# Reordered per-step work on the vector and tensor engines: the pre-FFN norm's sum over h2, and the x2 transposes relative to the second expert layer

A Trainium2 kernel in raw Bass, reviewed for correctness before it was run.

## The reference

~~~python
import numpy as np
import jax
import jax.numpy as jnp
def _softmax(x, axis=-1):
    return jax.nn.softmax(x, axis=axis)
def _gelu(x):
    return jax.nn.gelu(x, approximate=True)
def _silu(x):
    return jax.nn.silu(x)
def _sigmoid(x):
    return jax.nn.sigmoid(x)
def _layernorm(x, axis=-1, eps=1e-05):
    m = jnp.mean(x, axis=axis, keepdims=True)
    v = jnp.var(x, axis=axis, keepdims=True)
    return (x - m) / jnp.sqrt(v + eps)
def _scatter_add(tgt, idx, src, axis=0):
    return tgt.at[idx].add(src)
def _segment_sum(src, seg, n):
    return jax.ops.segment_sum(src, seg, n)
kernel_name = 'mk_vit_tower_d1_tok_img256_r4_f80869'
def setup_inputs(seed: int=0):
    np.random.seed(seed)
    _w = jnp.asarray
    def _rec_inputs():
        import jax
        import jax.numpy as jnp
        _rk = jax.random.key(seed)
        x = 7.22013e-05 + 1.00017 * jax.random.normal(jax.random.fold_in(_rk, 1), (16, 1, 224, 224), jnp.float32)
        return x
    x = _rec_inputs()
    def _L0_tok_setup():
        import jax, jax.numpy as jnp
        import numpy as np
        P = 8
        C = 1
        D = 64
        key = jax.random.key(seed)
        k1, k2, k3 = jax.random.split(key, 3)
        x = jax.random.normal(k1, (128, C, 64, 64), dtype=jnp.float32)
        patch_dim = P * P * C
        bound = 1.0 / np.sqrt(patch_dim)
        W = jax.random.uniform(k2, (D, patch_dim), dtype=jnp.float32, minval=-bound, maxval=bound)
        b = jax.random.uniform(k3, (D,), dtype=jnp.float32, minval=-bound, maxval=bound)
        return {'x': x, 'W': W, 'b': b}
    _L0_tok_all = _L0_tok_setup()
    _L0_tok_in = {k: v for k, v in _L0_tok_all.items() if k in ('W', 'b')}
    del _L0_tok_all
    def _L0_attn_setup():
        import jax, jax.numpy as jnp
        import numpy as np
        SEQ, BATCH, IN, HID = (512, 64, 64, 64)
        key = jax.random.key(seed)
        k1, k2, k3, k4, k5 = jax.random.split(key, 5)
        s = 1.0 / np.sqrt(HID)
        return {'x_in': jax.random.normal(k1, (SEQ, BATCH, IN), dtype=jnp.float32), 'W_ih': jax.random.uniform(k2, (HID, IN), jnp.float32, -s, s), 'W_hh': jax.random.uniform(k3, (HID, HID), jnp.float32, -s, s), 'b_ih': jax.random.uniform(k4, (HID,), jnp.float32, -s, s), 'b_hh': jax.random.uniform(k5, (HID,), jnp.float32, -s, s)}
    _L0_attn_all = _L0_attn_setup()
    _L0_attn_in = {k: v for k, v in _L0_attn_all.items() if k in ('W_ih', 'W_hh', 'b_ih', 'b_hh')}
    del _L0_attn_all
    def _L0_ffn_setup():
        import jax, jax.numpy as jnp
        import numpy as np
        B, S, H, F, E, K = (8, 1024, 64, 128, 16, 2)
        EPS = 1e-05
        key = jax.random.key(seed)
        ks = jax.random.split(key, 9)
        sc = 0.02
        return {'x': jax.random.normal(ks[0], (B, S, H), dtype=jnp.float32), 'gate_w': jax.random.normal(ks[1], (H, E), dtype=jnp.float32) * sc, 'gate_b': jnp.zeros((E,), dtype=jnp.float32), 'w1': jax.random.normal(ks[2], (E, H, F), dtype=jnp.float32) * sc, 'b1': jnp.zeros((E, F), dtype=jnp.float32), 'w2': jax.random.normal(ks[3], (E, F, H), dtype=jnp.float32) * sc, 'b2': jnp.zeros((E, H), dtype=jnp.float32), 'gamma': jnp.ones((H,), dtype=jnp.float32), 'beta': jnp.zeros((H,), dtype=jnp.float32)}
    _L0_ffn_all = _L0_ffn_setup()
    _L0_ffn_in = {k: v for k, v in _L0_ffn_all.items() if k in ('gate_w', 'gate_b', 'w1', 'b1', 'w2', 'b2', 'gamma', 'beta')}
    del _L0_ffn_all
    return {'x': x, 'L0_tok_W': _L0_tok_in['W'], 'L0_tok_b': _L0_tok_in['b'], 'L0_attn_W_ih': _L0_attn_in['W_ih'], 'L0_attn_W_hh': _L0_attn_in['W_hh'], 'L0_attn_b_ih': _L0_attn_in['b_ih'], 'L0_attn_b_hh': _L0_attn_in['b_hh'], 'L0_ffn_gate_w': _L0_ffn_in['gate_w'], 'L0_ffn_gate_b': _L0_ffn_in['gate_b'], 'L0_ffn_w1': _L0_ffn_in['w1'], 'L0_ffn_b1': _L0_ffn_in['b1'], 'L0_ffn_w2': _L0_ffn_in['w2'], 'L0_ffn_b2': _L0_ffn_in['b2'], 'L0_ffn_gamma': _L0_ffn_in['gamma'], 'L0_ffn_beta': _L0_ffn_in['beta']}
def reference(x, L0_tok_W, L0_tok_b, L0_attn_W_ih, L0_attn_W_hh, L0_attn_b_ih, L0_attn_b_hh, L0_ffn_gate_w, L0_ffn_gate_b, L0_ffn_w1, L0_ffn_b1, L0_ffn_w2, L0_ffn_b2, L0_ffn_gamma, L0_ffn_beta):
    import jax
    import jax.numpy as jnp
    def _L0_tok_ref(x, W, b):
        import jax, jax.numpy as jnp
        import numpy as np
        P = 8
        C = 1
        D = 64
        B, c, h, w = x.shape
        p = P
        xp = x.reshape(B, c, h // p, p, w // p, p)
        xp = jnp.transpose(xp, (0, 2, 4, 3, 5, 1))
        xp = xp.reshape(B, h // p * (w // p), p * p * c)
        return jnp.einsum('bnk,dk->bnd', xp, W) + b
    def _L0_attn_ref(x_in, W_ih, W_hh, b_ih, b_hh):
        import jax, jax.numpy as jnp
        import numpy as np
        SEQ, BATCH, IN, HID = (512, 64, 64, 64)
        xp = jnp.einsum('tbi,hi->tbh', x_in, W_ih) + b_ih + b_hh
        h0 = jnp.zeros((x_in.shape[1], W_hh.shape[0]), dtype=x_in.dtype)
        def step(h, xp_t):
            h_new = jnp.tanh(xp_t + h @ W_hh.T)
            return (h_new, h_new)
        _, hiddens = jax.lax.scan(step, h0, xp)
        return hiddens
    def _L0_ffn_ref(x, gate_w, gate_b, w1, b1, w2, b2, gamma, beta):
        import jax, jax.numpy as jnp
        import numpy as np
        B, S, H, F, E, K = (8, 1024, 64, 128, 16, 2)
        EPS = 1e-05
        gate_logits = x @ gate_w + gate_b
        topk_vals, topk_idx = jax.lax.top_k(gate_logits, K)
        topk_w = jax.nn.softmax(topk_vals, axis=-1)
        h = jax.nn.relu(jnp.einsum('bsh,ehf->bsef', x, w1) + b1)
        expert_out = jnp.einsum('bsef,efh->bseh', h, w2) + b2
        sel = jnp.take_along_axis(expert_out, topk_idx[:, :, :, None], axis=2)
        moe = jnp.sum(topk_w[..., None] * sel, axis=2)
        y = x + moe
        mu = jnp.mean(y, axis=-1, keepdims=True)
        var = jnp.var(y, axis=-1, keepdims=True)
        return (y - mu) / jnp.sqrt(var + EPS) * gamma + beta
    h = _L0_tok_ref(x, L0_tok_W, L0_tok_b)
    h = h + _L0_attn_ref(_layernorm(h, axis=-1), L0_attn_W_ih, L0_attn_W_hh, L0_attn_b_ih, L0_attn_b_hh)
    h = h + _L0_ffn_ref(_layernorm(h, axis=-1), L0_ffn_gate_w, L0_ffn_gate_b, L0_ffn_w1, L0_ffn_b1, L0_ffn_w2, L0_ffn_b2, L0_ffn_gamma, L0_ffn_beta)
    return h
_drawn_inputs = setup_inputs
def setup_inputs(seed=0):
    import zlib
    import numpy as np
    out = dict(_drawn_inputs(seed))
    spreads = {'L0_ffn_gate_b': (0.0, 0.1),
     'L0_ffn_b1': (0.0, 0.8),
     'L0_ffn_b2': (0.0, 0.1),
     'L0_ffn_gamma': (1.0, 0.2),
     'L0_ffn_beta': (0.0, 0.1)}
    factors = {'L0_ffn_w1': 6.298, 'L0_ffn_w2': 4.721}
    for name, (base, spread) in spreads.items():
        noise = np.random.default_rng([zlib.crc32(name.encode()), seed]).standard_normal(out[name].shape)
        drawn = base * np.exp(spread * noise) if base else spread * noise
        out[name] = jnp.asarray(drawn.astype(out[name].dtype))
    for name, factor in factors.items():
        out[name] = (out[name] * factor).astype(out[name].dtype)
    return out
~~~

## The kernel before

This version passed the check below.

~~~python
import concourse.bass as bass
from concourse import mybir
from contextlib import ExitStack
def vit_tower_kernel(nc, x_in, tok_w, tok_b, w_ih, w_hh, b_ih, b_hh, gate_w, gate_b,
                     w1, b1, w2, b2, gamma, beta, out):
    f32 = mybir.dt.float32
    f32r = mybir.dt.float32r
    i32 = mybir.dt.int32
    ALU = mybir.AluOpType
    ACT = mybir.ActivationFunctionType
    X = mybir.AxisListType.X
    D = w_ih.shape[0]
    STEPS = out.shape[0]
    P = out.shape[1]
    TILES = out.shape[2]
    TOK = P * TILES
    HALF = TOK // 2
    E = w1.shape[1]
    Q = E // 2
    F = w1.shape[2]
    K_IN = tok_w.shape[0]
    PAIRS = (TILES + 1) // 2
    EVEN = 2 * PAIRS
    FIRST = P * PAIRS
    REST = TOK - FIRST
    EPS = 1e-5
    FAR = -1.0e30
    RING = 4
    LANES = 3
    PARTS = 2
    assert 2 * D == 128 and F == 128 and FIRST <= 512 and HALF <= 512 and EVEN * D <= 512
    assert Q % RING == 0 and (STEPS - 4) % 2 == 0
    gates_dram = nc.dram_tensor("gates_dram", (STEPS, E, EVEN * P), f32)
    h2_dram = nc.dram_tensor("h2_dram", (STEPS, P, TILES, D), f32)
    ctx = ExitStack()
    with ctx:
        def sb(name, shape, dt=f32):
            return ctx.enter_context(nc.sbuf_tensor(name, shape, dt))
        def ps(name, banks):
            return ctx.enter_context(nc.psum_tensor(name, [128, 512 * banks], f32))
        def sem(name):
            return ctx.enter_context(nc.semaphore(name))
        tokw = sb("tokw", [K_IN + 1, D])
        wih = sb("wih", [2 * D, 2 * D])
        whh = sb("whh", [2 * D, 2 * D])
        rbias = sb("rbias", [2 * D, 2])
        rb = sb("rb", [2 * D, 1])
        w1f = sb("w1f", [2 * D, E, F])
        w1hi = sb("w1hi", [2 * D, E, F], f32r)
        w1lo = sb("w1lo", [2 * D, E, F], f32r)
        gwf = sb("gwf", [2 * D, E])
        gwhl = sb("gwhl", [2 * D, 2 * E], f32r)
        b1c = sb("b1c", [F, E])
        w2s = sb("w2s", [F, E, D])
        b2c = sb("b2c", [2 * D, Q])
        gbias = sb("gbias", [P, E])
        gam = sb("gam", [P, D])
        bet = sb("bet", [P, D])
        ident = sb("ident", [128, 128])
        rank_i = sb("rank_i", [P, E], i32)
        rank = sb("rank", [P, E])
        nhalf = sb("nhalf", [P, TILES])
        total = sb("total", [P, LANES, TILES])
        cen = sb("cen", [P, LANES, TILES, D])
        sq = sb("sq", [P, LANES, TILES, D])
        sumsq = sb("sumsq", [P, LANES, TILES])
        var = sb("var", [P, LANES, TILES])
        inv_std = sb("inv_std", [P, LANES, TILES])
        xcur = sb("xcur", [K_IN + 1, TOK])
        h1 = [sb(f"h1_{i}", [P, TILES, D]) for i in range(2)]
        xn1 = sb("xn1", [P, EVEN, D])
        xn1t = sb("xn1t", [2 * D, FIRST])
        hid = sb("hid", [2 * D, FIRST])
        h2 = sb("h2", [P, TILES, D])
        x2 = sb("x2", [P, TILES, D])
        x2hl = sb("x2hl", [P, TILES, 2, D], f32r)
        xt = [sb(f"xt{i}", [2 * D, TOK], f32r) for i in range(2)]
        lg = sb("lg", [P, TILES, E])
        hit = sb("hit", [P, TILES, E])
        best = [sb(f"best{i}", [P, TILES, E]) for i in range(2)]
        tv = sb("tv", [P, 9, TILES])
        gates = sb("gates", [P, EVEN, E])
        gt = sb("gt", [2 * E, FIRST])
        spread = [sb(f"spread{i}", [2 * D, Q, TOK]) for i in range(2)]
        hexp = [sb(f"hexp{i}", [F, TOK]) for i in range(RING)]
        prod = [sb(f"prod{i}", [2 * D, TOK]) for i in range(RING)]
        acc = [sb(f"acc{i}", [2 * D, TOK]) for i in range(2)]
        y = sb("y", [P, TILES, D])
        h2c = sb("h2c", [P, TILES, D])
        h2b = sb("h2b", [P, TILES, D])
        yn = sb("yn", [P, TILES, D])
        yo = sb("yo", [P, TILES, D])
        pZ = [ps(f"pZ{i}", 2) for i in range(2)]
        pO = ps("pO", 2)
        pA = ps("pA", 1)
        pB = ps("pB", 1)
        class Chain:
            def __init__(self, name, stages):
                self.sem, self.stages = sem(name), stages.split()
            def wait(self, eng, step, stage):
                eng.wait_ge(self.sem, step * len(self.stages) + self.stages.index(stage) + 1)
        EMBED = Chain("embed_stage", "h1 sum center rstd norm turned xn1t")
        MIX = Chain("mix_stage", "pre hid hid_turned h2 sum center rstd x2 hi lo turned_a turned_b xt_a xt_b")
        GATE = Chain("gate_stage", "logits hi_part biased max1 hit1 ranked1 first1 best1 without "
                                   "max2 hit2 ranked2 first2 best2 diff exp den p1 p2 g1 g2 gates turned gt")
        CLOSE = Chain("close_stage", "turned y_even y sum center rstd norm gamma out")
        NORM = Chain("norm_stage", "square sumsq var")
        FILL = 3
        embed_loaded = sem("embed_weights_loaded")
        cell_loaded = sem("cell_and_gate_weights_loaded")
        experts_loaded = sem("expert_weights_loaded")
        xload = sem("x_loaded")
        consts = sem("constants_set")
        rb_set = sem("rb_set")
        rank_set = sem("rank_set")
        gw_split = sem("gate_w_split")
        w1_split = sem("w1_split")
        h1_kept = sem("h1_kept")
        h2_stored = sem("h2_stored")
        h2_loaded = sem("h2_loaded")
        h2b_set = sem("h2b_set")
        gt_stored = sem("gates_stored")
        spread_in = [sem(f"spread_loaded_{i}") for i in range(PARTS)]
        z_ready = sem("z_ready")
        h_ready = sem("h_ready")
        y_ready = sem("y_ready")
        p_ready = sem("product_ready")
        summed = sem("product_summed")
        stored = sem("out_stored")
        def halves(tensor):
            return tensor[:, :].rearrange("p (b c) -> p b c", b=2)[:, :, 0:HALF]
        def tiles_of(bank):
            return bank[0:P, 0:TILES * D].rearrange("p (i d) -> p i d", d=D)
        def lanes_of(embed=False, mix=False, close=False):
            return slice(0 if embed else 1 if mix else 2, 3 if close else 2 if mix else 1)
        def over_d(ap):
            return ap.unsqueeze(2).to_broadcast([P, TILES, D])
        def over_e(ap):
            return ap.unsqueeze(2).to_broadcast([P, TILES, E])
        def over_tiles(ap, n):
            return ap.unsqueeze(1).to_broadcast([P, TILES, n])
        def known(value, bound):
            return isinstance(value, int) and value < bound
        def run(eng, body):
            body(-2, 0, mix=True, embed=True)
            body(-1, 1, gate=True, mix=True, embed=True)
            body(0, 0, experts=True, gate=True, mix=True, embed=True)
            with eng.Fori(0, (STEPS - 4) // 2) as i:
                t = 2 * i + 1
                body(t, 1, experts=True, gate=True, mix=True, embed=True, close=True)
                body(t + 1, 0, experts=True, gate=True, mix=True, embed=True, close=True)
            body(STEPS - 3, 1, experts=True, gate=True, mix=True, close=True)
            body(STEPS - 2, 0, experts=True, gate=True, close=True)
            body(STEPS - 1, 1, experts=True, close=True)
        block = ctx.enter_context(nc.Block())
        embed_loads = [(tokw[0:K_IN, :], tok_w), (tokw[K_IN:K_IN + 1, :], tok_b.unsqueeze(0))]
        cell_loads, expert_loads = [], []
        for k in range(2):
            rows = slice(k * D, (k + 1) * D)
            cell_loads += [(wih[rows, rows], w_ih), (whh[rows, rows], w_hh),
                           (rbias[rows, 0:1], b_ih.unsqueeze(1)), (rbias[rows, 1:2], b_hh.unsqueeze(1)),
                           (gwf[rows, :], gate_w)]
            expert_loads += [(w1f[rows, :, :], w1)]
        cell_loads += [(gbias[:, :], gate_b.partition_broadcast(P))]
        expert_loads += [(b1c[:, :], b1), (w2s[:, :, :], w2), (b2c[:, :], b2),
                         (gam[:, :], gamma.partition_broadcast(P)), (bet[:, :], beta.partition_broadcast(P))]
        CELL_LOADED = 16 * len(cell_loads)
        EXPERTS_LOADED = 16 * len(expert_loads)
        fills = [(xcur[K_IN:K_IN + 1, :], 1.0), (wih[:, :], 0.0), (whh[:, :], 0.0), (ident[:, :], 0.0),
                 (xn1[:, :, :], 0.0), (nhalf[:, :], -0.5), (hid[:, :], 0.0), (gates[:, :, :], 0.0)]
        ONES_SET, ZEROS_SET, RANK_SET, IDENT_SET = 1, 3, len(fills) + 1, len(fills) + 2
        @block.sync
        def _(sp):
            def load_x(s):
                if not known(s, 1):
                    EMBED.wait(sp, s - 1, "h1")
                sp.dma_start(xcur[0:K_IN, :], x_in[:, bass.ds(s * TOK, TOK)]).then_inc(xload, 16)
            def keep_h2(s):
                MIX.wait(sp, s, "h2")
                sp.dma_start(h2_dram[bass.ds(s, 1), :, :, :].rearrange("s p i d -> (s p) i d"),
                             h2[:, :, :]).then_inc(h2_stored, 16)
            def fetch_h2(s):
                sp.wait_ge(h2_stored, 16 * s + 16)
                if not known(s, 1):
                    sp.wait_ge(h2b_set, s)
                sp.dma_start(h2c[:, :, :], h2_dram[bass.ds(s, 1), :, :, :].rearrange("s p i d -> (s p) i d"))\
                    .then_inc(h2_loaded, 16)
            def spread_gates(s, par):
                GATE.wait(sp, s, "gt")
                rows = gates_dram[bass.ds(s, 1), :, :].rearrange("s e (i c) -> (s e) i c", i=PAIRS)
                for k in range(2):
                    n = TILES // 2 + 1 - k
                    sp.dma_start(rows[:, 0:n, k * P:(k + 1) * P],
                                 gt[k * E:(k + 1) * E, 0:n * P].rearrange("e (i p) -> e i p", p=P))\
                        .then_inc(gt_stored, 16)
                sp.wait_ge(gt_stored, 32 * s + 32)
                if not known(s, 2):
                    sp.wait_ge(p_ready, (s - 1) * 2 * Q)
                for part in range(PARTS):
                    for k in range(2):
                        q0, n = part * (Q // PARTS), Q // PARTS
                        src = gates_dram[bass.ds(s, 1), :, 0:TOK].rearrange("s (q k) n -> k s q n", k=2)[k]
                        sp.dma_start(spread[par][k * D:(k + 1) * D, q0:q0 + n, :],
                                     src[:, q0:q0 + n, :].to_broadcast([D, n, TOK])).then_inc(spread_in[part], 16)
            def store(s):
                CLOSE.wait(sp, s, "out")
                sp.dma_start(out[bass.ds(s, 1), :, :, :].rearrange("s p i d -> (s p) i d"), yo[:, :, :])\
                    .then_inc(stored, 16)
            def body(t, par, experts=False, gate=False, mix=False, embed=False, close=False):
                if embed:
                    load_x(t + 3)
                if known(t, -1):
                    for dst, src in expert_loads:
                        sp.dma_start(dst, src).then_inc(experts_loaded, 16)
                if close:
                    fetch_h2(t - 1)
                if mix:
                    keep_h2(t + 2)
                if gate:
                    spread_gates(t + 1, 1 - par)
                if close:
                    store(t - 1)
            load_x(0)
            for dst, src in embed_loads:
                sp.dma_start(dst, src).then_inc(embed_loaded, 16)
            sp.wait_ge(consts, ZEROS_SET)
            for dst, src in cell_loads:
                sp.dma_start(dst, src).then_inc(cell_loaded, 16)
            run(sp, body)
            fetch_h2(STEPS - 1)
            store(STEPS - 1)
            sp.wait_ge(stored, 16 * STEPS)
        @block.gpsimd
        def _(pool):
            for k, (dst, value) in enumerate(fills):
                if k:
                    pool.wait_ge(consts, k)
                nc.gpsimd.memset(dst, value).then_inc(consts, 1)
            pool.wait_ge(consts, len(fills))
            nc.gpsimd.iota(rank_i[:, :], pattern=[[-1, E]], base=E, channel_multiplier=0).then_inc(consts, 1)
            pool.wait_ge(consts, RANK_SET)
            nc.gpsimd.affine_select(out=ident[:, :], in_=ident[:, :], compare_op=ALU.not_equal, fill=1.0,
                                    base=0, pattern=[[-1, 128]], channel_multiplier=1).then_inc(consts, 1)
            def rstd(chain, n, lane):
                NORM.wait(pool, n, "var")
                nc.gpsimd.tensor_tensor(inv_std[:, lane, :], var[:, lane, :], nhalf[:, :], ALU.pow)\
                    .then_inc(chain.sem, 1)
            def add(step, q, par):
                n = step * Q + q
                pool.wait_ge(p_ready, 2 * n + 2)
                if q == 0:
                    MIX.wait(pool, step, "xt_b")
                    sofar = xt[par][:, :].bitcast(f32)
                else:
                    pool.wait_ge(summed, n)
                    sofar = acc[par][:, :]
                nc.gpsimd.tensor_tensor(acc[par][:, :], sofar, prod[q % RING][:, :], ALU.add).then_inc(summed, 1)
            def add_beta(s):
                pool.wait_ge(experts_loaded, EXPERTS_LOADED)
                pool.wait_ge(h2_loaded, 16 * s + 16)
                if not known(s, 1):
                    CLOSE.wait(pool, s - 1, "out")
                nc.gpsimd.tensor_tensor(h2b[:, :, :], h2c[:, :, :], over_tiles(bet[:, :], D), ALU.add)\
                    .then_inc(h2b_set, 1)
            def body(t, par, experts=False, gate=False, mix=False, embed=False, close=False):
                for u in range(E):
                    if experts and u % 2 == 1:
                        if u > 1:
                            add(t, u // 2 - 1, par)
                        elif not known(t, 1):
                            add(t - 1, Q - 1, 1 - par)
                    if close and u == 2:
                        add_beta(t - 1)
                    if embed and u == 11:
                        rstd(EMBED, t + FILL, 0)
                    if mix and u == 12:
                        rstd(MIX, t + FILL, 1)
                    if close and u == 13:
                        rstd(CLOSE, t + FILL, 2)
            rstd(EMBED, 0, 0)
            run(pool, body)
            add(STEPS - 1, Q - 1, (STEPS - 1) % 2)
            add_beta(STEPS - 1)
            rstd(CLOSE, STEPS + FILL, 2)
        @block.scalar
        def _(act):
            def keep_h1(s, par):
                EMBED.wait(act, s, "h1")
                if not known(s, 2):
                    MIX.wait(act, s - 2, "h2")
                nc.scalar.activation(h1[par][:, :, :], tiles_of(pB), ACT.Copy).then_inc(h1_kept, 1)
            def keep_xt(s, par):
                MIX.wait(act, s, "turned_b")
                if not known(s, 2):
                    act.wait_ge(summed, (s - 2) * Q + 1)
                nc.scalar.activation(xt[par][:, 0:FIRST], pA[:, 0:FIRST], ACT.Copy).then_inc(MIX.sem, 1)
                nc.scalar.activation(xt[par][:, FIRST:TOK], pB[:, 0:REST], ACT.Copy).then_inc(MIX.sem, 1)
            def square(lanes):
                nc.scalar.activation(sq[:, lanes, :, :], cen[:, lanes, :, :], ACT.Square).then_inc(NORM.sem, 1)
            def keep_xn1t(s):
                EMBED.wait(act, s, "turned")
                if not known(s, 1):
                    MIX.wait(act, s - 1, "pre")
                nc.scalar.activation(xn1t[:, :], pB[:, 0:FIRST], ACT.Copy).then_inc(EMBED.sem, 1)
            def body(t, par, experts=False, gate=False, mix=False, embed=False, close=False):
                for u in range(E):
                    if experts:
                        n = t * E + u
                        act.wait_ge(z_ready, n + 1)
                        if not known(n, RING):
                            act.wait_ge(y_ready, t * E + 2 * (u // 2) - RING + 2)
                        nc.scalar.activation(hexp[u % RING][:, :].rearrange("p (b c) -> p b c", b=2),
                                             halves(pZ[u % 2]), ACT.Relu, bias=b1c[:, u:u + 1])\
                            .then_inc(h_ready, 1)
                    if gate and u == 1:
                        keep_xt(t + 1, 1 - par)
                    if embed and u == 5:
                        keep_h1(t + 3, 1 - par)
                    if mix and u == 2:
                        MIX.wait(act, t + 2, "pre")
                        nc.scalar.activation(hid[:, :], pA[:, 0:FIRST], ACT.Tanh, bias=rb[:, 0:1])\
                            .then_inc(MIX.sem, 1)
                    if gate and u == 6:
                        GATE.wait(act, t + 1, "diff")
                        nc.scalar.activation(tv[:, 5, :], tv[:, 4, :], ACT.Exp).then_inc(GATE.sem, 1)
                    if gate and u == 10:
                        GATE.wait(act, t + 1, "turned")
                        if not known(t, 0):
                            act.wait_ge(gt_stored, 32 * t + 32)
                        nc.scalar.activation(gt[:, :], pB[0:2 * E, 0:FIRST], ACT.Copy).then_inc(GATE.sem, 1)
                    if u == 11 and (mix or close):
                        if embed:
                            EMBED.wait(act, t + 3, "center")
                        if mix:
                            MIX.wait(act, t + 2, "center")
                        if close:
                            CLOSE.wait(act, t - 1, "center")
                        square(lanes_of(embed, mix, close))
                    if known(t, 0) and gate and u == 12:
                        act.wait_ge(experts_loaded, EXPERTS_LOADED)
                        nc.scalar.activation(w1hi[:, :, :], w1f[:, :, :], ACT.Copy).then_inc(w1_split, 1)
                    if embed and u == 15:
                        keep_xn1t(t + 3)
                    if mix and u == 15:
                        MIX.wait(act, t + 2, "x2")
                        nc.scalar.activation(x2hl[:, :, 0, :], x2[:, :, :], ACT.Copy).then_inc(MIX.sem, 1)
            keep_h1(0, 0)
            EMBED.wait(act, 0, "center")
            square(lanes_of(embed=True))
            keep_xn1t(0)
            act.wait_ge(cell_loaded, CELL_LOADED)
            nc.scalar.activation(gwhl[:, 0:E], gwf[:, :], ACT.Copy).then_inc(gw_split, 1)
            act.wait_ge(rb_set, 1)
            run(act, body)
            CLOSE.wait(act, STEPS - 1, "center")
            square(lanes_of(close=True))
        @block.vector
        def _(dve):
            def norm_sum(chain, s, lane, src):
                nc.vector.tensor_reduce(total[:, lane, :], src, X, ALU.add).then_inc(chain.sem, 1)
            def norm_center(chain, s, lane, src):
                chain.wait(dve, s, "sum")
                nc.vector.scalar_tensor_tensor(out=cen[:, lane, :, :], in0=over_d(total[:, lane, :]), scalar=-1.0 / D,
                                               in1=src, op0=ALU.mult, op1=ALU.add).then_inc(chain.sem, 1)
            def norm_var(n, lanes):
                NORM.wait(dve, n, "square")
                nc.vector.tensor_reduce(sumsq[:, lanes, :], sq[:, lanes, :, :], X, ALU.add).then_inc(NORM.sem, 1)
                NORM.wait(dve, n, "sumsq")
                nc.vector.tensor_scalar(var[:, lanes, :], sumsq[:, lanes, :], 1.0 / D, EPS, ALU.mult, ALU.add)\
                    .then_inc(NORM.sem, 1)
            def norm_scale(chain, s, lane, dst):
                chain.wait(dve, s, "rstd")
                nc.vector.tensor_tensor(dst, cen[:, lane, :, :], over_d(inv_std[:, lane, :]), ALU.mult)\
                    .then_inc(chain.sem, 1)
            def embed_sum(s, par):
                dve.wait_ge(h1_kept, s + 1)
                norm_sum(EMBED, s, 0, h1[par][:, :, :])
            def close_add(s):
                CLOSE.wait(dve, s, "turned")
                for bank, first, end in ((pA, 0, PAIRS), (pB, PAIRS, TILES)):
                    parts = bank[0:P, 0:(end - first) * 2 * D].rearrange("p (i k d) -> p i d k", k=2, d=D)
                    nc.vector.tensor_reduce(y[:, first:end, :], parts, X, ALU.add).then_inc(CLOSE.sem, 1)
            def close_sum(s):
                CLOSE.wait(dve, s, "y")
                norm_sum(CLOSE, s, 2, y[:, :, :])
            def bias_logits(s):
                GATE.wait(dve, s, "logits")
                parts = pB[0:P, 0:TILES * 2 * E].rearrange("p (i k e) -> p k i e", e=E, k=2)
                nc.vector.tensor_tensor(lg[:, :, :], parts[:, 0, :, :], over_tiles(gbias[:, :], E), ALU.add)\
                    .then_inc(GATE.sem, 1)
                GATE.wait(dve, s, "hi_part")
                nc.vector.tensor_tensor(lg[:, :, :], parts[:, 1, :, :], lg[:, :, :], ALU.add).then_inc(GATE.sem, 1)
            def find(s, k):
                top, mark, one = tv[:, k, :], tv[:, 2 + k, :], best[k]
                GATE.wait(dve, s, "without" if k else "biased")
                nc.vector.tensor_reduce(top, lg[:, :, :], X, ALU.max).then_inc(GATE.sem, 1)
                GATE.wait(dve, s, f"max{k + 1}")
                nc.vector.tensor_tensor(hit[:, :, :], lg[:, :, :], over_e(top), ALU.is_equal).then_inc(GATE.sem, 1)
                GATE.wait(dve, s, f"hit{k + 1}")
                nc.vector.tensor_tensor(hit[:, :, :], hit[:, :, :], over_tiles(rank[:, :], E), ALU.mult)\
                    .then_inc(GATE.sem, 1)
                GATE.wait(dve, s, f"ranked{k + 1}")
                nc.vector.tensor_reduce(mark, hit[:, :, :], X, ALU.max).then_inc(GATE.sem, 1)
                GATE.wait(dve, s, f"first{k + 1}")
                nc.vector.tensor_tensor(one[:, :, :], hit[:, :, :], over_e(mark), ALU.is_equal).then_inc(GATE.sem, 1)
            def find_first(s):
                find(s, 0)
                GATE.wait(dve, s, "best1")
                nc.vector.scalar_tensor_tensor(out=lg[:, :, :], in0=best[0][:, :, :], scalar=FAR, in1=lg[:, :, :],
                                               op0=ALU.mult, op1=ALU.add).then_inc(GATE.sem, 1)
            def find_second(s):
                find(s, 1)
                nc.vector.tensor_tensor(tv[:, 4, :], tv[:, 1, :], tv[:, 0, :], ALU.subtract).then_inc(GATE.sem, 1)
            def gate_weights(s):
                GATE.wait(dve, s, "exp")
                nc.vector.tensor_scalar(tv[:, 6, :], tv[:, 5, :], 1.0, None, ALU.add).then_inc(GATE.sem, 1)
                GATE.wait(dve, s, "den")
                nc.vector.reciprocal(tv[:, 7, :], tv[:, 6, :]).then_inc(GATE.sem, 1)
                GATE.wait(dve, s, "p1")
                nc.vector.tensor_tensor(tv[:, 8, :], tv[:, 5, :], tv[:, 7, :], ALU.mult).then_inc(GATE.sem, 1)
                GATE.wait(dve, s, "p2")
                nc.vector.tensor_tensor(best[0][:, :, :], best[0][:, :, :], over_e(tv[:, 7, :]), ALU.mult)\
                    .then_inc(GATE.sem, 1)
                nc.vector.tensor_tensor(best[1][:, :, :], best[1][:, :, :], over_e(tv[:, 8, :]), ALU.mult)\
                    .then_inc(GATE.sem, 1)
                GATE.wait(dve, s, "g2")
                nc.vector.tensor_tensor(gates[:, 0:TILES, :], best[0][:, :, :], best[1][:, :, :], ALU.add)\
                    .then_inc(GATE.sem, 1)
            def product(step, q, par):
                n = step * Q + q
                if q % (Q // PARTS) == 0:
                    dve.wait_ge(spread_in[q // (Q // PARTS)], (step + 1) * 2 * 16)
                if not known(n, RING):
                    dve.wait_ge(summed, n - RING + 1)
                for b in range(2):
                    dve.wait_ge(y_ready, 2 * n + b + 1)
                    nc.vector.scalar_tensor_tensor(
                        out=prod[q % RING][:, b * HALF:(b + 1) * HALF], in0=halves(pO)[:, b, :],
                        scalar=b2c[:, q:q + 1], in1=spread[par][:, q, b * HALF:(b + 1) * HALF],
                        op0=ALU.add, op1=ALU.mult).then_inc(p_ready, 1)
            def close_gamma(s):
                CLOSE.wait(dve, s, "norm")
                nc.vector.tensor_tensor(yn[:, :, :], yn[:, :, :], over_tiles(gam[:, :], D), ALU.mult)\
                    .then_inc(CLOSE.sem, 1)
            def close_out(s):
                CLOSE.wait(dve, s, "gamma")
                dve.wait_ge(h2b_set, s + 1)
                if not known(s, 1):
                    dve.wait_ge(stored, 16 * s)
                nc.vector.tensor_tensor(yo[:, :, :], yn[:, :, :], h2b[:, :, :], ALU.add).then_inc(CLOSE.sem, 1)
            def body(t, par, experts=False, gate=False, mix=False, embed=False, close=False):
                g, s, a, c = t + 1, t + 2, t + 3, t - 1
                for u in range(E):
                    if experts and u % 2 == 1:
                        if u > 1:
                            product(t, u // 2 - 1, par)
                        elif not known(t, 1):
                            product(t - 1, Q - 1, 1 - par)
                    if gate and u == 3:
                        bias_logits(g)
                        find_first(g)
                    if mix and u == 5:
                        MIX.wait(dve, s, "hid_turned")
                        dve.wait_ge(h1_kept, s + 1)
                        if not known(s, 1):
                            dve.wait_ge(h2_stored, 16 * s)
                        nc.vector.tensor_tensor(h2[:, :, :], tiles_of(pA), h1[par][:, :, :], ALU.add)\
                            .then_inc(MIX.sem, 1)
                    if gate and u == 5:
                        find_second(g)
                    if gate and u == 7:
                        gate_weights(g)
                    if close and u == 7:
                        close_add(c)
                    if mix and u == 7:
                        MIX.wait(dve, s, "h2")
                        norm_sum(MIX, s, 1, h2[:, :, :])
                    if embed and u == 7:
                        embed_sum(a, 1 - par)
                    if close and u == 9:
                        close_sum(c)
                    if mix and u == 9:
                        norm_center(MIX, s, 1, h2[:, :, :])
                    if embed and u == 9:
                        norm_center(EMBED, a, 0, h1[1 - par][:, :, :])
                    if close and u == 9:
                        norm_center(CLOSE, c, 2, y[:, :, :])
                    if u == 11 and (mix or close):
                        norm_var(t + FILL, lanes_of(embed, mix, close))
                    if known(t, 0) and gate and u == 13:
                        dve.wait_ge(w1_split, 1)
                        nc.vector.tensor_tensor(w1lo[:, :, :], w1f[:, :, :], w1hi[:, :, :].bitcast(f32), ALU.subtract)\
                            .then_inc(w1_split, 1)
                    if embed and u == 13:
                        norm_scale(EMBED, a, 0, xn1[:, 0:TILES, :])
                    if mix and u == 13:
                        norm_scale(MIX, s, 1, x2[:, :, :])
                    if mix and u == 15:
                        MIX.wait(dve, s, "hi")
                        nc.vector.tensor_tensor(x2hl[:, :, 1, :], x2[:, :, :], x2hl[:, :, 0, :].bitcast(f32),
                                                ALU.subtract).then_inc(MIX.sem, 1)
                    if close and u == 15:
                        norm_scale(CLOSE, c, 2, yn[:, :, :])
                        close_gamma(c)
                        close_out(c)
            embed_sum(0, 0)
            norm_center(EMBED, 0, 0, h1[0][:, :, :])
            norm_var(0, lanes_of(embed=True))
            dve.wait_ge(cell_loaded, CELL_LOADED)
            nc.vector.tensor_tensor(rb[:, :], rbias[:, 0:1], rbias[:, 1:2], ALU.add).then_inc(rb_set, 1)
            norm_scale(EMBED, 0, 0, xn1[:, 0:TILES, :])
            dve.wait_ge(gw_split, 1)
            nc.vector.tensor_tensor(gwhl[:, E:2 * E], gwf[:, :], gwhl[:, 0:E].bitcast(f32), ALU.subtract)\
                .then_inc(gw_split, 1)
            dve.wait_ge(consts, RANK_SET)
            nc.vector.tensor_copy(rank[:, :], rank_i[:, :]).then_inc(rank_set, 1)
            dve.wait_ge(rank_set, 1)
            run(dve, body)
            last = STEPS - 1
            product(last, Q - 1, last % 2)
            close_add(last)
            close_sum(last)
            norm_center(CLOSE, last, 2, y[:, :, :])
            norm_var(STEPS + FILL, lanes_of(close=True))
            norm_scale(CLOSE, last, 2, yn[:, :, :])
            close_gamma(last)
            close_out(last)
        @block.tensor
        def _(pe):
            pe.wait_ge(embed_loaded, 16 * len(embed_loads))
            pe.wait_ge(consts, ONES_SET)
            def embed_in(s):
                pe.wait_ge(xload, 16 * s + 16)
                if not known(s, 2):
                    GATE.wait(pe, s - 2, "biased")
                elif not known(s, 1):
                    EMBED.wait(pe, s - 1, "xn1t")
                for i in range(TILES):
                    last = nc.tensor.matmul(tiles_of(pB)[:, i, :], xcur[:, i * P:(i + 1) * P], tokw[:, :],
                                            start=True, stop=True)
                last.then_inc(EMBED.sem, 1)
            def embed_turn(s):
                EMBED.wait(pe, s, "norm")
                if not known(s, 2):
                    GATE.wait(pe, s - 2, "gt")
                for i in range(PAIRS):
                    last = nc.tensor.transpose(pB[:, i * P:(i + 1) * P],
                                               xn1[:, 2 * i:2 * i + 2, :].rearrange("p a d -> p (a d)"),
                                               ident[0:P, 0:P])
                last.then_inc(EMBED.sem, 1)
            def recur(s):
                EMBED.wait(pe, s, "xn1t")
                if not known(s, 1):
                    MIX.wait(pe, s - 1, "xt_b")
                nc.tensor.matmul(pA[:, 0:FIRST], wih[:, :], xn1t[:, :], start=True, stop=False)
                nc.tensor.matmul(pA[:, 0:FIRST], whh[:, :], hid[:, :], start=False, stop=True).then_inc(MIX.sem, 1)
            def hidden_turn(s):
                MIX.wait(pe, s, "hid")
                for i in range(PAIRS):
                    last = nc.tensor.transpose(pA[0:P, i * 2 * D:(i + 1) * 2 * D], hid[:, i * P:(i + 1) * P],
                                               ident[:, :])
                last.then_inc(MIX.sem, 1)
            def x2_turn(s, mix):
                MIX.wait(pe, s, "lo")
                if mix:
                    EMBED.wait(pe, s + 1, "xn1t")
                for bank, first, end in ((pA, 0, PAIRS), (pB, PAIRS, TILES)):
                    for i in range(first, end):
                        last = nc.tensor.transpose(bank[:, (i - first) * P:(i - first + 1) * P],
                                                   x2hl[:, i, :, :].bitcast(f32).rearrange("p a d -> p (a d)"),
                                                   ident[0:P, 0:P])
                    last.then_inc(MIX.sem, 1)
            def logits(s, par):
                MIX.wait(pe, s, "xt_b")
                if known(s, 1):
                    pe.wait_ge(gw_split, 2)
                for i in range(TILES):
                    last = nc.tensor.matmul(pB[0:P, i * 2 * E:(i + 1) * 2 * E], xt[par][:, i * P:(i + 1) * P],
                                            gwhl[:, :], start=True, stop=True)
                last.then_inc(GATE.sem, 1)
            def gates_turn(s, embed, close):
                GATE.wait(pe, s, "gates")
                if close:
                    CLOSE.wait(pe, s - 2, "y")
                elif embed:
                    pe.wait_ge(h1_kept, s + 3)
                for i in range(PAIRS):
                    last = nc.tensor.transpose(pB[0:2 * E, i * P:(i + 1) * P],
                                               gates[:, 2 * i:2 * i + 2, :].rearrange("p a e -> p (a e)"),
                                               ident[0:P, 0:P])
                last.then_inc(GATE.sem, 1)
            def first_layer(t, e, par):
                n = t * E + e
                if e == 0:
                    MIX.wait(pe, t, "xt_b")
                if known(n, 1):
                    pe.wait_ge(w1_split, 2)
                if not known(n, 2):
                    pe.wait_ge(h_ready, n - 1)
                for b in range(2):
                    for k, w in enumerate((w1hi, w1lo)):
                        last = nc.tensor.matmul(halves(pZ[e % 2])[:, b, :], w[:, e, :],
                                                xt[par][:, b * HALF:(b + 1) * HALF], start=(k == 0), stop=(k == 1))
                last.then_inc(z_ready, 1)
            def second_layer(t, q):
                n = t * Q + q
                pe.wait_ge(h_ready, 2 * n + 2)
                for b in range(2):
                    if not known(n, 1):
                        pe.wait_ge(p_ready, 2 * n - 1 + b)
                    for k in range(2):
                        e = 2 * q + k
                        last = nc.tensor.matmul(halves(pO)[k * D:(k + 1) * D, b, :], w2s[:, e, :],
                                                hexp[e % RING][:, b * HALF:(b + 1) * HALF], start=True, stop=True)
                    last.then_inc(y_ready, 1)
            def sum_turn(s, par, gate=False, mix=False, embed=False):
                pe.wait_ge(summed, s * Q + Q)
                if mix:
                    MIX.wait(pe, s + 3, "h2")
                if embed:
                    pe.wait_ge(h1_kept, s + 5)
                elif gate:
                    GATE.wait(pe, s + 2, "biased")
                for bank, first, end in ((pA, 0, PAIRS), (pB, PAIRS, TILES)):
                    for i in range(first, end):
                        last = nc.tensor.transpose(bank[0:P, (i - first) * 2 * D:(i - first + 1) * 2 * D],
                                                   acc[par][:, i * P:(i + 1) * P], ident[:, :])
                last.then_inc(CLOSE.sem, 1)
            def body(t, par, experts=False, gate=False, mix=False, embed=False, close=False):
                for u in range(E):
                    if experts:
                        first_layer(t, u, par)
                    if gate and u == 1:
                        x2_turn(t + 1, mix)
                    if mix and u == 2:
                        recur(t + 2)
                    if gate and u == 3:
                        logits(t + 1, 1 - par)
                    if mix and u == 4:
                        hidden_turn(t + 2)
                    if embed and u == 5:
                        embed_in(t + 3)
                    if close and u == 7:
                        sum_turn(t - 1, 1 - par, gate, mix, embed)
                    if gate and u == 10:
                        gates_turn(t + 1, embed, close)
                    if experts and u % 2 == 1:
                        if u > 1:
                            second_layer(t, u // 2 - 1)
                        elif not known(t, 1):
                            second_layer(t - 1, Q - 1)
                    if embed and u == 15:
                        embed_turn(t + 3)
            embed_in(0)
            pe.wait_ge(consts, IDENT_SET)
            embed_turn(0)
            pe.wait_ge(cell_loaded, CELL_LOADED)
            run(pe, body)
            second_layer(STEPS - 1, Q - 1)
            sum_turn(STEPS - 1, (STEPS - 1) % 2)
def kernel(**inputs):
    import numpy as np
    import concourse.bacc as bacc
    from concourse import mybir as mb
    from concourse.bass_utils import run_bass_kernel_spmd
    steps, _, height, width = inputs["x"].shape
    patch = 8
    rows, cols = height // patch, width // patch
    d = inputs["L0_tok_W"].shape[0]
    tiles = 7
    p = rows * cols // tiles
    def a(name):
        return np.asarray(inputs["L0_" + name])
    x = np.asarray(inputs["x"]).reshape(steps, rows, patch, cols, patch).transpose(2, 4, 0, 1, 3)
    x = x.reshape(patch * patch, steps, p, tiles).transpose(0, 1, 3, 2).reshape(patch * patch, -1)
    arrays = {
        "x_in": x, "tok_w": a("tok_W").T, "tok_b": a("tok_b"), "w_ih": a("attn_W_ih").T, "w_hh": a("attn_W_hh").T,
        "b_ih": a("attn_b_ih"), "b_hh": a("attn_b_hh"), "gate_w": a("ffn_gate_w"), "gate_b": a("ffn_gate_b"),
        "w1": a("ffn_w1").transpose(1, 0, 2), "b1": a("ffn_b1").T, "w2": a("ffn_w2").transpose(1, 0, 2),
        "b2": a("ffn_b2").reshape(-1, 2, d).transpose(1, 2, 0).reshape(2 * d, -1), "gamma": a("ffn_gamma"), "beta": a("ffn_beta"),
    }
    arrays = {k: np.ascontiguousarray(v) for k, v in arrays.items()}
    nc = bacc.Bacc("TRN2", target_bir_lowering=False, num_devices=1)
    args = [nc.dram_tensor(k, v.shape, mb.dt.from_np(v.dtype), kind="ExternalInput").ap() for k, v in arrays.items()]
    out = nc.dram_tensor("out", (steps, p, tiles, d), mb.dt.float32, kind="ExternalOutput").ap()
    vit_tower_kernel(nc, *args, out)
    r = run_bass_kernel_spmd(nc, [arrays], core_ids=[0])
    return r.results[0]["out"].reshape(steps, rows * cols, d)
~~~

## The change

The software-pipelined tower keeps its stages and semaphores, and only places two pieces of work at other points of the 16-slot body. On the vector engine, the row sum of `h2` for the second layernorm is issued in slot 5, soon after `h2` is formed, instead of in slot 7. On the tensor engine, slot 1 first finishes the previous step's last expert pair with `second_layer(t - 1, Q - 1)` and then does the transposes of `x2hl`. The last expert pair of the previous step can then start on the tensor engine without the waits of `x2_turn`.

~~~diff
--- before.py
+++ after.py
@@ -471,9 +471,9 @@
                     if gate and u == 7:
                         gate_weights(g)
                     if close and u == 7:
                         close_add(c)
-                    if mix and u == 7:
+                    if mix and u == 5:
                         MIX.wait(dve, s, "h2")
                         norm_sum(MIX, s, 1, h2[:, :, :])
                     if embed and u == 7:
                         embed_sum(a, 1 - par)
@@ -629,10 +629,8 @@
             def body(t, par, experts=False, gate=False, mix=False, embed=False, close=False):
                 for u in range(E):
                     if experts:
                         first_layer(t, u, par)
-                    if gate and u == 1:
-                        x2_turn(t + 1, mix)
                     if mix and u == 2:
                         recur(t + 2)
                     if gate and u == 3:
                         logits(t + 1, 1 - par)
@@ -648,8 +646,10 @@
                         if u > 1:
                             second_layer(t, u // 2 - 1)
                         elif not known(t, 1):
                             second_layer(t - 1, Q - 1)
+                    if gate and u == 1:
+                        x2_turn(t + 1, mix)
                     if embed and u == 15:
                         embed_turn(t + 3)
             embed_in(0)
             pe.wait_ge(consts, IDENT_SET)
~~~

## The check

The check is the build for the chip, then a run in the instruction-level simulator with its race detector on. The run must end, and the outputs must be finite and agree with the reference within bounds. The ways it can end:

A. it passes
B. a data race: two accesses to the same memory (SBUF, PSUM or DRAM) that nothing orders, a PSUM bank conflict among them
C. a semaphore race: a wait that different increments can meet, or an increment or clear that is not ordered with a wait and can change what the wait sees
D. deadlock or hang: instructions wait on each other for ever, whether the build finds the cycle, the simulator stops, or the run times out
E. NaN or inf turns up in an output or on the way
F. wrong values: finite, but they differ from the reference by more than the check allows
G. a read of memory that was never written or still holds another tile's data, or an access out of bounds
H. the build refuses the kernel: no space, an operand or instruction that the hardware rules do not allow, or a check of the builder such as low-precision accumulation
I. the chip stops the program with an error

## The review, before the run

Sizes: STEPS 16, P 112, TILES 7, TOK 784, HALF 392, FIRST 448, E 16, Q 8. The numbers below take t = 4 where they need a step.

**Tensor-engine order in slot 1 (deadlock).** This place deserves the least trust, because `x2_turn` feeds `keep_xt`, which blocks ScalarE inside its own slot 1.
- `second_layer(3, 7)` has n = 31. It waits for `h_ready` 64 and `p_ready` 61 and 62.
- `h_ready` 64 comes from ScalarE's slot 15 of body 3, before ScalarE reaches `keep_xt`.
- `p_ready` 62 is `product(3, 6)`, in VectorE's slot 15 of body 3. That product needs the `y_ready` of `second_layer(3, 6)`, `spread_in`, and `summed` 27, all from earlier work.
- Nothing there needs `turned_b` or `xt_b` of step 5, so no cycle closes through `keep_xt`.

`x2_turn(5)` still waits for `lo` of step 5 and `xn1t` of step 6. Both are made in slot 15 of body 3 and neither depends on the moved `second_layer`.

ScalarE's slots 0 and 1 need `y_ready` 62, given by `second_layer(3, 6)`. Slot 2 needs 64, given by `second_layer(3, 7)`. The tensor engine's `first_layer(4, 2)` needs `h_ready` 65, which is slot 0 of ScalarE. All can be met.

**Edges.** Bodies -2 and -1 have no experts. In body 0, `known(0, 1)` skips `second_layer`, so `x2_turn` simply follows `first_layer(0, 1)`. Body 14 calls `x2_turn(15, False)`. Its `lo` wait follows `hi`, which ScalarE issues after the last `gt` copy out of `pB`.

**PSUM.** `second_layer` writes only `pO`; `x2_turn` writes only `pA` and `pB`.
- `pO` reuse is held by `pe.wait_ge(p_ready, 2 * n - 1 + b)`, unchanged.
- The last readers of `pA` (`close_add`, VectorE) and `pB` (`keep_xn1t`, or `gt` at the end) come before `lo` or the explicit EMBED wait.
- `recur`, in slot 2, still follows `x2_turn` and waits for `xt_b`; `logits` does the same in slot 3.

The skill's PSUM page makes bank and quadrant the unit of collision between engines. No pair of engines newly shares one. The accumulating groups in `recur` and `first_layer` are not split.

**hexp, xt, x2hl.** `hexp` slots 2 and 3 are reused only after `y_ready` 64. `xt` is guarded by `summed` and by the `z_ready` waits of the previous step. `x2hl` is rewritten only after the MIX chain passes `xt_b` and the next `pre`. None of this relies on `x2_turn` preceding `second_layer`.

**The sum of h2 on VectorE.** In slot 5 the source order is the `h2` add, `find_second`, then `MIX.wait(dve, s, "h2")` and `norm_sum`. The read after write on the same engine is therefore still semaphore-guarded. The skill's VectorE page says the pipeline drain does not provide that by itself.

**MIX counts.** There are fourteen increments per step. For s = 6, `h2` brings the semaphore to 88 and `sum` to 89. `norm_center` in slot 9 waits for 89. `h2` and `sum` are both VectorE increments, separated by the wait, so no other engine can supply either value. The waits on "h2" in `keep_h2`, `keep_h1` and `sum_turn` are lower bounds, so an earlier `sum` does not harm them. Nothing but `norm_center` waits on "sum".

**total lane 1.** The earlier reader is `norm_center(MIX, s - 1)`, in slot 9 of the previous body. VectorE later waits for `square`, which ScalarE issued after `center`. The overwrite in slot 5 is ordered. Lanes 0 and 2 are disjoint.

**h2.** Its overwrite still waits for `h2_stored`. The sum and the store both only read it.

**Find and gate order.** `find_second` gets no operand from MIX and still issues `diff` before ScalarE's slot 6 needs it. `gate_weights` stays in slot 7.

**Values, shapes, dtypes.** No operand, access pattern or arithmetic order changes, and no new allocation is made. Finite agreement carries over from the previous version.

Chances: A 95%, B 1.5%, C 0.5%, D 2%, E 0.2%, F 0.4%, G 0.2%, H 0.1%, I 0.1%.

Forecast: A

## The result

The version passed the check.

## An earlier try

An earlier version of this change failed with a semaphore race:

~~~text
SemaphoreRace: PE (I-2402) waits for semaphore $101 mix_stage >= 14, which can be met by Activation (I-719) (incremented it to 14) and also by PE (I-2400) (incremented it to 15): on hardware the wait may pass after either.
~~~

From that version to this one:

~~~diff
--- before.py
+++ after.py
@@ -551,7 +551,7 @@
             def recur(s):
                 EMBED.wait(pe, s, "xn1t")
                 if not known(s, 1):
-                    MIX.wait(pe, s - 1, "xt_a")
+                    MIX.wait(pe, s - 1, "xt_b")
                 nc.tensor.matmul(pA[:, 0:FIRST], wih[:, :], xn1t[:, :], start=True, stop=False)
                 nc.tensor.matmul(pA[:, 0:FIRST], whh[:, :], hid[:, :], start=False, stop=True).then_inc(MIX.sem, 1)
             def hidden_turn(s):
~~~

## Which parts matter

Each of these was run through the same check:

- the change without its part at lines 475 to 475 (from `if mix and u == 7:`) of the kernel before: passed the check
- the change without its part at lines 633 to 634 (from `if gate and u == 1:`) of the kernel before: failed with a data race ("PsumBankConflict: PSUM bank conflict (core 0): Activation READ(pA) and the earlier PE WRITE(pA) both use PSUM bank 6, partitions 0-31, and nothing orders them: the earlier instruction is PE instruction #39 and engine Activation is only synchronized with PE instructions through #35. Two engines may not access one 2048-byte PSUM bank within the same 32-partition quadrant at the same time, reads included and whether or not their bytes overlap (here partitions 0-127 on PE and 0-127 on Activation): the bank is one single-ported RAM per partition and the hardw")
- the change without its part at lines 652 to 652 (from `if embed and u == 15:`) of the kernel before: deadlocked ("DeadlockException: Deadlock detected! / simulate(): machine quiescent with 26 timeline(s) still parked — deadlock: /   core 0 I-1331: parked on SemWait { wait: SyncWait { sync_type: semaphore, id: 102, ant_name: Some("gate_stage"), wait_mode: sem_ge_imm, wait_value: Some(1), wait_reg: None }, receive_overhead_ns: 7 }")

## Why

The risky place is slot 1 of the tensor-engine body. There `second_layer(t - 1, Q - 1)` now comes before `x2_turn(t + 1, mix)`.

**No new cycle.** With n = 8(t - 1) + 7, `second_layer` waits through `pe.wait_ge(h_ready, 2 * n + 2)` and `pe.wait_ge(p_ready, 2 * n - 1 + b)`.
- The first count, 16t, is reached by ScalarE's slot 15 of the previous body, before `keep_xt` in slot 1.
- The second, at most 2n, is reached by `product(t - 1, 6)`. VectorE issues that in slot 15 before it writes `lo`.

Neither needs `turned_b` or `xt_b` of step t + 1, so the call cannot wait on the transposes it now precedes. In return, `x2_turn` needs only `lo` and `xn1t`, both made in slot 15 of the previous body.

**The transposes must still precede `recur`.** `recur(t + 2)` in slot 2 waits for `xt_b` of step t + 1, which ScalarE gives in `keep_xt` after `turned_b`. Only `x2_turn` gives `turned_b`.

The run without the new call shows the chain when the transposes are missing, in body -1. In code order, ScalarE stands in slot 1 at `MIX.wait(act, s, "turned_b")`, the tensor engine in slot 2 at `recur(1)`, and VectorE in slot 3 at `GATE.wait(dve, s, "logits")`, which is value 1. VectorE waits for the tensor engine's `logits(0)`. That sits behind `recur(1)`, which waits for ScalarE, which waits for transposes that never come. The message shows the `gate_stage` wait for 1; the other two waits follow from the code. Moving `x2_turn` past `recur` should close the same wait; not run.

**pA and pB.** `x2_turn` itself does not wait for `xt_a` or `xt_b`. After it, only the waits in `recur` and `logits` keep the tensor engine off the banks while `keep_xt` reads them.

The run that kept the old call as well had two `x2_turn` calls per step. Counting only matmuls and transposes from 1, in source order:
- prologue: 7 + 4
- body -2: 2 + 4 + 7 + 4, which reaches 28
- first `x2_turn(0)`: 29 to 35
- second `x2_turn(0)`: 36 to 42, of which 36 to 39 write `pA`

ScalarE had synchronized through #35 and the conflicting write is #39. The second set of transposes had no wait against `keep_xt`. On this count, the conflict came from the duplicated call, not from the new position.

**The semaphore count.** In `MIX`, `xt_a` of step 0 is 13, `xt_b` is 14, and `pre` of step 1 is 15. The earlier try let `recur` go at `xt_a`. For `pA` alone that is enough, because the first copy has finished reading it. But `recur(1)` then increments `mix_stage` while the second copy's increment may still be pending. `logits(0)` waits for 14, which either can supply. It could then start before `xt` columns 448 to 783 are written and while `pB` is still being read. `MIX.wait(pe, s - 1, "xt_b")` orders 14 before 15. That line was the only difference between the failing try and this version.

**The sum of h2.** `MIX.wait(dve, s, "h2")` moved with `norm_sum`, so the read still follows the add. Without this move the change also passed, so it is optional. Dropping that wait would leave this same-engine read after write without a wait of its own, and in body -2, where `find_second` does not run, with nothing between the two instructions; not run.

**Not settled.** No run shows the reordering is faster. The two failing runs leave the call missing or doubled, so neither isolates the order of `second_layer` and `x2_turn`; the passing runs and the code above carry that point.

## On a chip

Nothing shown ran on a chip, so the speed gain and the agreement of values there stay open. The Trainium skill's page on ScalarE activation tables gives error bounds of the shipped table fits for functions such as Exp and Tanh, so the reference comparison would need repeating; how closely the simulator models those tables is not shown.

## The review in hindsight

The forecast was right. The deciding step was the trace of `second_layer(3, 7)`: it waits for `h_ready` 64 and `p_ready` 61 and 62, and "Nothing there needs `turned_b` or `xt_b` of step 5, so no cycle closes through `keep_xt`." The edge bodies were covered too, including the body where `second_layer` is skipped.

One real gap is in the semaphore part. The MIX counts section worked out only `h2` and `sum`. The wait of `recur` appears only under PSUM: "`recur`, in slot 2, still follows `x2_turn` and waits for `xt_b`". The earlier try shows that this wait also carries the count: with `xt_a` instead, increments 14 and 15 come from two engines in no fixed order. Listing the producer of each stage around the step boundary (ScalarE for `xt_b`, the tensor engine for the next `pre`) would have shown why `xt_b` is the stage needed. The conclusion did not suffer, because the reviewed code has the stronger wait.

## What to carry to other kernels

When one semaphore counts the stages of a chain across several engines, check at every handover that the next increment is ordered after the immediately preceding one, by its own wait or through other waits. A wait that suffices for the buffer may still let two increments swap and satisfy someone else's threshold. When a call is moved within an engine's program, list what it waits for and what later calls on that engine need from it, including results that return through another engine. Runs that leave the call missing or doubled do not by themselves test its new position.
